# A change to a kernel

A Trainium2 kernel in raw Bass. Each change is traced through the code before it is run; then its result is given, and at the end why.

## The inputs

From the reference program:

~~~python
kernel_name = 'mk_prb_d4_jaxref_r8_3b6b15'
~~~

The reference program's inputs, by name, type and shape:

~~~text
L0_attn_x: float32 [4, 1024, 128]
L0_attn_Wk: float32 [128, 128]
L0_attn_Wv: float32 [128, 128]
L0_attn_Wq: float32 [128, 128]
L0_attn_Wout: float32 [128, 128]
L0_attn_W0: float32 [128, 128]
L0_attn_W1: float32 [128, 128]
L0_attn_Wg_decay: float32 [1, 128]
L0_attn_bg_decay: float32 [1]
L0_attn_Wg_lr: float32 [1, 128]
L0_attn_bg_lr: float32 [1]
L0_attn_Wg_mom: float32 [1, 128]
L0_attn_bg_mom: float32 [1]
L0_ffn_w12: float32 [8, 512, 128]
L0_ffn_w3: float32 [8, 128, 256]
L0_ffn_gate_w: float32 [8, 128]
L1_attn_Wq: float32 [128, 128]
L1_attn_bq: float32 [128]
L1_attn_Wk: float32 [128, 128]
L1_attn_bk: float32 [128]
L1_attn_Wv: float32 [128, 128]
L1_attn_bv: float32 [128]
L1_attn_Wo: float32 [128, 128]
L1_attn_bo: float32 [128]
L1_ffn_w_gate: int32 [384, 128]
L1_ffn_w_up: int32 [384, 128]
L1_ffn_w_down: int32 [128, 384]
L2_attn_ln_g: float32 [128]
L2_attn_ln_b: float32 [128]
L2_attn_mix_w: float32 [128, 1, 3]
L2_attn_mix_b: float32 [128]
L2_attn_Wi: float32 [128, 128]
L2_attn_bi: float32 [128]
L2_attn_Wsin: float32 [128, 32]
L2_attn_bsin: float32 [32]
L2_attn_Wd: float32 [128, 32]
L2_attn_bd: float32 [32]
L2_attn_Wsel: float32 [128, 32]
L2_attn_bsel: float32 [32]
L2_attn_Wso: float32 [32, 128]
L2_attn_bso: float32 [128]
L2_attn_Wg: float32 [128, 128]
L2_attn_bg: float32 [128]
L2_attn_Wout: float32 [128, 128]
L2_attn_bout: float32 [128]
L2_ffn_w_gate: int32 [384, 128]
L2_ffn_w_up: int32 [384, 128]
L2_ffn_w_down: int32 [128, 384]
L3_attn_pos_phases: float32 [2048, 128]
L3_attn_Wpv: float32 [128, 128]
L3_attn_bpv: float32 [128]
L3_attn_Wk: float32 [128, 128]
L3_attn_bk: float32 [128]
L3_attn_Wkv: float32 [128, 128]
L3_attn_bkv: float32 [128]
L3_attn_Wg1: float32 [256, 128]
L3_attn_bg1: float32 [128]
L3_attn_Wg2: float32 [128, 1]
L3_attn_bg2: float32 [1]
L3_attn_Wb1: float32 [128, 64]
L3_attn_bb1: float32 [64]
L3_attn_Wb2: float32 [64, 2]
L3_attn_bb2: float32 [2]
L3_attn_ln_g: float32 [128]
L3_attn_ln_b: float32 [128]
L3_attn_Wo: float32 [128, 128]
L3_attn_bo: float32 [128]
L3_ffn_w_gate: float32 [352, 128]
L3_ffn_w_up: float32 [352, 128]
L3_ffn_w_down: float32 [128, 352]
~~~

## The kernel

This version passes the check below. Parts that the changes do not touch are left out, as marked.

~~~python
import numpy as np
import concourse.bass as bass
from concourse import mybir
from contextlib import ExitStack
D = 128
T = 512
NT = 8
NB = 4
SEQ = 1024
E = 8
EH = 256
FH = 384
# ... lines 13 to 37 left out
def stage(last, names, rounds=1):
    names = names.split()
    plain = [n.rstrip("<>") for n in names]
    early = [i for i, n in enumerate(names) if n.endswith("<")]
    late = [i for i, n in enumerate(names) if n.endswith(">")]
    shift = {p: n.endswith(">") - n.endswith("<") for n, p in zip(names, plain)}
    first = early[0] if early else 0
    base = last + len(names) - first if early else last
    return {"names": plain, "n": len(names), "base": base, "shift": shift, "next": [first],
            "end": base + rounds * len(names) + (late[-1] + 1 if late else 0)}
def step(s, name, then=None):
    i, n = s["names"].index(name), s["n"]
    assert s["next"][0] == i, (name, s["names"][s["next"][0]])
    s["next"][0] = (i + 1) % n if then is None else s["names"].index(then)
    return 1 + (s["next"][0] - i - 1) % n
def done(s, name, t=0):
    return (t + s["shift"][name]) * s["n"] + (s["base"] + 1 + s["names"].index(name))
def free(s, name, t):
    assert s["base"] >= s["n"] * 2
    return done(s, name, t) - s["n"]
START = 60
def build(nc, x_dram, pack_dram, ints_dram, rows_dram, sel_dram, out_dram):
# ... lines 60 to 62 left out
    ctx = ExitStack()
    with ctx:
        def sb(name, shape, dt=f32):
            return ctx.enter_context(nc.sbuf_tensor(name, shape, dt))
        def sem(name):
            return ctx.enter_context(nc.semaphore(name))
        bank = [ctx.enter_context(nc.psum_tensor(f"bank{i}", [128, 512], f32)) for i in range(8)]
        W = sb("W", [128, bounds[-1]])
        IW = sb("IW", [128, 6 * FH], i32)
        ROWS = sb("ROWS", [128, 262])
        SEL = sb("SEL", [128, E * 128], bf16)
        def w(name, a=0, b=None, p=128):
            c, n = at[name]
            return W[0:p, c + a:c + (n if b is None else b)]
        ident, center, mean_col = w("ident"), w("center"), w("mean")
        X = sb("X", [128, NT * T])
        XN = sb("XN", [128, NT * T])
        FW = w("w12", 0, 6 * FH)
        cen = sb("cen", [128, T])
        sq = sb("sq", [128, T])
        nv = sb("nv", [128, 8])
        ny = sb("ny", [128, 8])
        nt = sb("nt", [128, 8])
        xn = [sb("xn0", [128, T]), sb("xn1", [128, T])]
        S = [sb(f"s{i}", [128, T]) for i in range(20)]
# ... lines 88 to 92 left out
        KE = sb("KE", [128, 2, 4, 256])
        KF = sb("KF", [128, 2, 4, 128])
        Q2 = [sb("Q20", [128, T]), sb("Q21", [128, T])]
        KVM = sb("KVM", [128, 3 * 128])
        COS, SIN = w("w3", 0, SEQ), w("w3", SEQ, 2 * SEQ)
        HAL = sb("HAL", [128, SEQ + 2])
        XSH = sb("XSH", [128, SEQ + 1])
        KC = sb("KC", [128, SEQ + 1])
        KS = sb("KS", [128, SEQ + 1])
        QWT = sb("QWT", [128, 2 * QH + 3 * 128])
        QT = w("w12", 6 * FH, 6 * FH + 4 * QH).rearrange("p (a c) -> p a c", a=4)
        QV, QE = (XN[:, i * 4 * QH:(i + 1) * 4 * QH].rearrange("p (a c) -> p a c", a=4) for i in range(2))
        QS = sb("QS", [128, 88])
        QR = sb("QR", [128, 88])
# ... lines 107 to 113 stand in the diff
        def each_tile(names):
            return " ".join(f"{n}.{j}" for j in range(2) for n in names.split())
        def early(names):
            return " ".join(n + "<" for n in names.split())
        ROOT = "n0 n1 n2 n3 n4 n5 n6 n7 n8 n9 n10 n11"
        ROOT2, ROOTG = ROOT.replace("n", "m"), ROOT.replace("n", "g")
        QUANT = "amax scale recip nudge v exp magic sum round out"
        quant = lambda p: " ".join(p + n for n in QUANT.split())
        up = stage(START, "fold")
# ... lines 123 to 130 left out
                                     "g0a g0b g0c w0n w0t fold1 fold2 p1 p2 pick1 pick2 prob hi r1 mid r2 lo identb "
                                     + " ".join(f"p24_{i}" for i in range(NT)))
        half = range(2 * E)
        mp = stage(wp["end"], "u " + " ".join(
            (f"pb{s // 2} " if s % 2 == 0 else "") + f"h{s}" + (f" w{s - 1}" if s else "") for s in half) + " w15", NT)
        ma = stage(wa["end"], "us " + " ".join((f"pb{s // 2} " if s % 2 == 0 else "") + f"sil{s}" for s in half), NT)
        md = stage(wd["end"], " ".join(f"gated{s}" for s in half) + " x", NT)
        ml = stage(START, " ".join(f"weighted{s}" for s in half), NT)
        rp = stage(mp["end"], "qg qu qd")
# ... lines 140 to 149 stand in the diff
        ba = stage(aa["end"], "xs.0 dt.0 dsig.0 st.0 u.0 g.0 sq.0< cens.0< xs.1 dt.1 dsig.1 st.1 u.1 g.1 sq.1< cens.1< "
                   "fs0.0 fs1.0 fs2.0 sq2.0< cens2.0< sq2.1< cens2.1< fs0.1 fs1.1 fs2.1 h.0< c0.0< h.1< c0.1<", NB)
        bd = stage(ad["end"], "drive.0 scan.0 ss.0 drive.1 scan.1 ss.1 fh0.0 " + early(ROOT) + " yu.0 gy.0 bl.0 fh1.0 "
                   "xn.0< fh2.0 xn.1< x.0 fh0.1 yu.1 " + early(ROOT2) + " gy.1 bl.1 fh1.1 xh.0< fh2.1 xh.1< x.1 "
                   "c1.0< c2.0< c1.1< c2.1<", NB)
        bl = stage(al["end"], "xo.0 xo.1", NB)
        cp = stage(bp["end"], "vg bz tc0> tc1> tc2> down> trq gct gcs gu0 gu1 cen< var< spread< gu2 gu3 cen2 var2 spread2 wo "
                              "kv< gin< bh< key< pv< tr<", NT)
        ca = stage(ba["end"], "vgt bwt tq0> tq1> tq2> xqt sq< cens< fs0 fs1 fs2 sq2 cens2 ln fs3 "
# ... lines 159 to 162 left out
        cl = stage(bl["end"], "wc ws rc rs pos tc ts ksum", NT)
        def tile_of(tensor, t):
            return tensor[:, bass.ds(t * T, T)]
        def blk(ap, i):
            return ap[:, i * 128:(i + 1) * 128]
        def centre(pe, P, name, src, then=None):
            pe.matmul(bank[0][:], center, src, start=True, stop=True).then_inc(pe_done, step(P, name, then))
        def variance(pe, P, name, squares, then=None):
            for k, tile in enumerate(squares):
# ... lines 172 to 180 stand in the diff
            pe.wait_ge(dve_done, last)
            centre(pe, P, "cen" + s, src)
            pe.wait_ge(act_done, done(A, "sq" + s, t))
            variance(pe, P, "var" + s, [sq])
            pe.wait_ge(dve_done, done(V, "n11" + s, t))
            spread(pe, P, "spread" + s, 0, then)
        def norm_scalar(act, P, A, t, s="", k="", then=None):
            act.wait_ge(pe_done, done(P, "cen" + k + s, t))
            act.activation(sq[:], bank[0][:], ACT.Square).then_inc(act_done, step(A, "sq" + k + s))
            act.activation(cen[:], bank[0][:], ACT.Copy).then_inc(act_done, step(A, "cens" + k + s, then))
        def root_vector(dve, V, t, src, low, op, s="", r=ROOT, ny=ny, then=None):
# ... lines 192 to 206 left out
        def norm_vector(dve, P, A, V, t, out, name, s="", r=ROOT, k="", then=None):
            dve.wait_ge(pe_done, done(P, "var" + k + s, t))
            root_vector(dve, V, t, bank[1][:, 0:4], 1e-5, ALU.add, s, r)
            dve.wait_ge(pe_done, done(P, "spread" + k + s, t))
            dve.wait_ge(act_done, done(A, "cens" + k + s, t))
            dve.tensor_tensor(out, bank[1][:], cen[:], ALU.mult).then_inc(dve_done, step(V, name + s, then))
        def quantize(dve, V, t, v, n, tmp, scales, recips, out, p, s="", then=None):
# ... lines 214 to 246 left out
        def gradients_tensor(pe):
# ... lines 248 to 253 left out
            def body(t, j, last):
# ... lines 255 to 261 left out
                    centre(pe, gp, "cen", tile_of(X, t + 1))
# ... lines 263 to 297 left out
            centre(pe, gp, "cen", tile_of(X, 0), "var")
# ... lines 299 to 303 left out
        def gradients_scalar(act):
# ... lines 305 to 308 left out
            def body(t, j, last):
                act.wait_ge(pe_done, done(gp, "pre", t))
                act.activation(a1[:], bank[2][:], ACT.Silu).then_inc(act_done, step(ga, "a1", "th" if last else None))
                if not last:
                    act.wait_ge(pe_done, done(gp, "cen", t + 1))
                    act.activation(sq[:], bank[0][:], ACT.Square).then_inc(act_done, step(ga, "sq"))
                act.wait_ge(pe_done, done(gp, "pretok", t))
                act.activation(th[:], bank[3][:], ACT.Tanh, scale=0.5).then_inc(act_done, step(ga, "th"))
                act.activation(a1tok[:], bank[3][:], ACT.Silu).then_inc(act_done, step(ga, "a1tok", "xntok" if last else None))
                if not last:
                    act.activation(cen[:], bank[0][:], ACT.Copy).then_inc(act_done, step(ga, "cens"))
                act.wait_ge(pe_done, done(gp, "xntok", t))
                act.activation(xntok[:], bank[7][:], ACT.Copy).then_inc(act_done, step(ga, "xntok"))
# ... lines 322 to 325 left out
        def gradients_vector(dve):
# ... lines 327 to 332 left out
            def root(t, then=None):
                dve.wait_ge(pe_done, done(gp, "var", t))
                root_vector(dve, gd, t, bank[1][:, 0:4], 1e-5, ALU.add, then=then)
            def product(t, j, then=None):
                dve.wait_ge(pe_done, done(gp, "spread", t))
                dve.wait_ge(act_done, done(ga, "cens", t))
                dve.tensor_tensor(xn[j][:], bank[1][:], cen[:], ALU.mult).then_inc(dve_done, step(gd, "xn", then))
            def save(t, j, then=None):
                dve.wait_ge(dve_done, done(gd, "xn", t))
                dve.tensor_copy(tile_of(XN, t), xn[j][:]).then_inc(dve_done, step(gd, "saved", then))
            def body(t, j, last):
# ... lines 344 to 477 left out
        def before(st, name, s, t, back, n=2 * E):
            return done(st, f"{name}{s - back}", t) if s >= back else free(st, f"{name}{s - back + n}", t)
        def experts_tensor(pe):
            pe.wait_ge(dve_done, done(wd, "p24_7"))
            pe.wait_ge(moe_in, 32)
            with pe.Fori(0, NB) as b:
                for j in range(2):
                    t = b * 2 + j
                    xt = tile_of(XN, t)
                    y = bank[6 + j]
                    def down(s):
# ... lines 489 to 563 left out
        def later_vector(dve):
# ... lines 565 to 587 left out
            dve.tensor_copy(QdT[0:96, 256:384], bank[2][0:96, 256:384]).then_inc(dve_done, step(rd, "qd"))
            dve.memset(HAL[:, 0:1], 0.0).then_inc(dve_done, step(rd, "hal0"))
            dve.memset(HAL[:, SEQ + 1:SEQ + 2], 0.0).then_inc(dve_done, step(rd, "hal1"))
            dve.memset(XSH[:, 0:1], 0.0).then_inc(dve_done, step(rd, "xsh0"))
            dve.memset(KC[:, 0:1], 0.0).then_inc(dve_done, step(rd, "kc0"))
            dve.memset(KS[:, 0:1], 0.0).then_inc(dve_done, step(rd, "ks0"))
            dve.tensor_tensor(smalls[0:64, 16:17], w("l3_Wb2", 0, 1, 64), w("l3_Wb2", 1, 2, 64), ALU.subtract).then_inc(dve_done, step(rd, "wdiff"))
            dve.tensor_scalar(smalls[:, 17:18], w("l2_bg"), 0.5, None, ALU.mult)
            dve.memset(smalls[:, 21:22], 0.5)
            dve.tensor_scalar(Wso4, Wso4, -0.25, None, ALU.mult)
            dve.tensor_scalar(smalls[0:96, 18:19], w("l2_b3", p=96), 0.5, None, ALU.mult)
            dve.tensor_scalar(smalls[:, 19:20], ROWS[:, 3:4], 0.5, None, ALU.mult).then_inc(dve_done, step(rd, "hb"))
# ... lines 600 to 738 stand in the diff
        xs2, dt2, st2 = S[6:8], S[8:10], S[10:12]
        xh2, sig2, ss2 = [S[12], S[18]], Q2, [KE2[:], half_of(XSH, 0)]
        dr2, yu2 = half_of(KS, 0), CT[:]
# ... lines 742 to 751 stand in the diff
                j = int(j)
                second = kind[-1] == "2"
                two = "2" if second else ""
                if kind == "cen" or kind == "cen2":
                    if j:
                        pe.wait_ge(act_done, done(ba, "cens" + two + ".0", b))
                    elif second:
                        pe.wait_ge(act_done, done(ba, "cens.1", b))
                    if second:
                        pe.wait_ge(dve_done, done(bd, f"xn.{j}", b))
                    centre(pe, bp, name, tile_of(XN if second else X, b * 2 + j), then)
                elif kind == "var" or kind == "var2":
                    pe.wait_ge(act_done, done(ba, "sq" + two + ".1", b))
                    variance(pe, bp, name, sq2, then)
                else:
                    if j:
                        pe.wait_ge(dve_done, done(bd, ("xh" if second else "xn") + ".0", b))
                    else:
# ... lines 770 to 786 stand in the diff
                    if j:
                        pe.wait_ge(act_done, done(ba, "g.0", b))
# ... lines 789 to 795 stand in the diff
                    if j == 0:
                        pe.wait_ge(act_done, done(ba, "g.1", b))
                    up(0, s, j, "y" + s)
                    next_norm(("var", "var2")[j])
                    pe.wait_ge(dve_done, done(bd, "ss" + s, b))
                    pe.matmul(bank[5][:], Wso4, ss2[j][low, :], start=True, stop=True).then_inc(pe_done, step(bp, "y" + s))
                    up(1, s, j, "gu2" + s)
                    next_norm(("spread.0", "spread2.0")[j])
                    pe.wait_ge(dve_done, done(bd, "fh0" + s, b))
                    up(2, s, j, "out" + s)
                    next_norm(("spread.1", "spread2.1")[j])
                    pe.wait_ge(dve_done, done(bd, "bl" + s, b))
                    if j:
                        pe.wait_ge(dve_done, done(bd, "x.0", b))
                    pe.matmul(bank[7][:], w("l2_Wout"), bl2[j], start=True, stop=False)\
# ... lines 811 to 821 stand in the diff
            first = "cen.0 cen.1 var spread.0 spread.1 cen2.0 cen2.1 var2 spread2.0 spread2.1 s3.0".split()
            for i in range(10):
                norm(first[i], 0, first[i + 1])
            sequences(pe, body)
        def norm2_tensor(pe, P, A, V, src, t):
            centre(pe, P, "cen2", src)
            pe.wait_ge(act_done, done(A, "sq2", t))
            variance(pe, P, "var2", [sq])
            pe.wait_ge(dve_done, done(V, "m11", t))
            spread(pe, P, "spread2")
        def norm2_scalar(act, P, A, t):
            act.wait_ge(pe_done, done(P, "cen2", t))
# ... lines 834 to 841 left out
        def space_scalar(act):
            def squares(b, k, j, then=None):
                act.wait_ge(pe_done, done(bp, f"cen{k}.{j}", b))
                act.activation(sq2[j], bank[0][:], ACT.Square).then_inc(act_done, step(ba, f"sq{k}.{j}", then and f"cens{k}.{j}"))
                act.activation(cen2[j], bank[0][:], ACT.Copy).then_inc(act_done, step(ba, f"cens{k}.{j}", then))
# ... lines 847 to 854 left out
            def body(b, last):
                for j in range(2):
# ... lines 857 to 861 left out
                    act.wait_ge(act_done, done(ba, "dt" + s, b))
                    act.activation(sig2[j][low, :], dt2[j][low, :], ACT.Identity, bias=smalls[low, 21:22], scale=0.5)\
                       .then_inc(act_done, step(ba, "dsig" + s))
                    act.activation(st2[j][low, :], bank[4][64:96, :], ACT.Tanh, bias=smalls[64:96, 18:19], scale=0.5)\
                       .then_inc(act_done, step(ba, "st" + s))
                    act.wait_ge(pe_done, done(bp, "u" + s, b))
                    act.activation(u2[j][:], bank[2][:], ACT.Tanh, bias=w("l2_bi")).then_inc(act_done, step(ba, "u" + s))
                    act.wait_ge(pe_done, done(bp, "g" + s, b))
                    act.activation(g2[j][:], bank[3][:], ACT.Tanh, bias=smalls[:, 17:18], scale=0.5)\
                       .then_inc(act_done, step(ba, "g" + s, ("xs.1", "fs0.0")[j] if last else None))
                    if not last:
# ... lines 873 to 881 stand in the diff
                if not last:
                    taps(b + 1)
            squares(0, "", 0, "sq.1")
            squares(0, "", 1, "sq2.0")
            squares(0, "2", 0, "sq2.1")
            squares(0, "2", 1, "h.0")
            taps(0, "xs.0")
            sequences(act, body)
        def space_vector(dve):
            def root(b, k, then=None):
                dve.wait_ge(pe_done, done(bp, "var" + k, b))
                root_vector(dve, bd, b, bank[1][:, 0:8], 1e-5, ALU.add, "", ROOT2 if k else ROOT, then=then)
            def product(b, k, j, then=None):
                dve.wait_ge(pe_done, done(bp, f"spread{k}.{j}", b))
                dve.wait_ge(act_done, done(ba, f"cens{k}.{j}", b))
                out = xh2[j][:] if k else tile_of(XN, b * 2 + j)
                dve.tensor_tensor(out, bank[1][:], cen2[j], ALU.mult).then_inc(dve_done, step(bd, ("xh" if k else "xn") + f".{j}", then))
            def taps(b, then=None):
                for j in range(2):
                    tap = lambda k: HAL[:, T * j + k:T * j + k + T]
                    dve.wait_ge(act_done, done(ba, f"c0.{j}", b))
                    dve.scalar_tensor_tensor(MIX[j][:], tap(1), w("l2_mix", 1, 2), MIX[j][:], ALU.mult, ALU.add)\
                       .then_inc(dve_done, step(bd, f"c1.{j}"))
                    dve.wait_ge(dve_done, done(bd, f"c1.{j}", b))
                    dve.wait_ge(act_done, done(ba, "h.1", b))
                    dve.scalar_tensor_tensor(MIX[j][:], tap(2), w("l2_mix", 2, 3), MIX[j][:], ALU.mult, ALU.add)\
# ... lines 908 to 916 stand in the diff
                    if j:
                        dve.wait_ge(dve_done, done(bd, "scan.0", b))
                    dve.scalar_tensor_tensor(dr2[low, :], dt2[j][low, :], 1.0, xs2[j][low, :], ALU.subtract, ALU.mult)\
                       .then_inc(dve_done, step(bd, "drive" + s))
                    dve.wait_ge(dve_done, done(bd, "drive" + s, b))
                    dve.tensor_tensor_scan(STATE[j][low, :], sig2[j][low, :], dr2[low, :], 0.0 if j == 0 else STATE[0][low, T - 1:T],
                                           ALU.mult, ALU.add).then_inc(dve_done, step(bd, "scan" + s))
                    dve.wait_ge(dve_done, done(bd, "scan" + s, b))
                    dve.scalar_tensor_tensor(ss2[j][low, :], st2[j][low, :], 1.0, STATE[j][low, :], ALU.add, ALU.mult)\
                       .then_inc(dve_done, step(bd, "ss" + s))
                for j in range(2):
                    s = f".{j}"
                    xt = tile_of(X, b * 2 + j)
# ... lines 930 to 961 left out
        def space_gpsimd(pool):
            with pool.Fori(0, NB) as b:
                for j in range(2):
                    xt = tile_of(X, b * 2 + j)
# ... lines 966 to 987 left out
        def phase_tensor(pe):
            def norm(t):
                pe.wait_ge(act_done, done(ca, "tq1", t - 2))
                norm_tensor(pe, cp, ca, cd, tile_of(X, t), t, done(cd, "xh", t - 2))
            def project(t, j):
                x_, before_ = XSH[:, shifted(j)], XSH[:, shifted(j, -1)]
# ... lines 994 to 1007 left out
            def down(t, beside=True):
                pe.wait_ge(dve_done, done(cd, "h_out", t))
                for c in range(3):
                    to = (bank[0], bank[1], bank[4])[c]
# ... lines 1012 to 1020 left out
            def body(t, j, first, last):
# ... lines 1022 to 1067 left out
                norm_tensor(pe, cp, ca, cd, tile_of(X, 0), 0, bd["end"], then="kv")
                project(0, 0)
            peeled_rounds(pe, start, body, lambda: down(NT - 1, False))
        def phase_scalar(act):
# ... lines 1072 to 1091 left out
            def body(t, j, first, last):
                def silu(i, then=None):
                    act.wait_ge(pe_done, done(cp, f"gu{i}", t))
                    if i >= 2:
                        act.wait_ge(dve_done, done(cd, f"fh{i - 2}", t))
                    act.activation(fs3[i % 2][:, 0:QH], GB[i % 2][0][:, 0:QH], ACT.Silu).then_inc(act_done, step(ca, f"fs{i}", then))
# ... lines 1098 to 1121 left out
        def phase_vector(dve):
            flat = lambda a: a.rearrange("p a c -> p (a c)")
            def update(t, j):
                xt = tile_of(X, t)
                dve.tensor_tensor(xt, xt, XSH[:, shifted(j)], ALU.add).then_inc(dve_done, step(cd, "xo"))
                dve.wait_ge(dve_done, done(cd, "xo", t))
                dve.wait_ge(pe_done, done(cp, "down", t))
                dve.scalar_tensor_tensor(xt, bank[2][:], w("l3_bo"), xt, ALU.add, ALU.add).then_inc(dve_done, step(cd, "x"))
            def norm(t, j):
                dve.wait_ge(pe_done, done(cp, "tr", t - 1))
                norm_vector(dve, cp, ca, cd, t, XSH[:, shifted(j)], "xn")
            def body(t, j, first, last):
# ... lines 1134 to 1137 left out
                def gated(i):
                    dve.wait_ge(act_done, done(ca, f"fs{i}", t))
                    dve.tensor_tensor(QV[:, i, :], fs3[i % 2][:, 0:QH], GB[i % 2][1][:, 0:QH], ALU.mult)\
                       .then_inc(dve_done, step(cd, f"fh{i}"))
# ... lines 1142 to 1173 left out
                dve.tensor_tensor(bl3[:], bl3[:], bws3[:], ALU.mult).then_inc(dve_done, step(cd, "bd"))
# ... lines 1175 to 1184 left out
        def phase_gpsimd(pool):
            def body(t, j):
# ... lines 1187 to 1329 left out
~~~

## The check

Each version is built for the chip and then run in the instruction-level simulator with its race detector on. The run must end, and the outputs must be finite and agree with the reference within bounds. A version can fail by a data race, a semaphore race, a deadlock, NaN or inf, wrong values, a read of memory that it has not written, or a refusal by the build. The simulator fills memory that was never written with NaN and refuses most reads of bytes that still belong to an earlier tile.

## Change 1, to the kernel above

~~~diff
--- before.py
+++ after.py
@@ -107,7 +107,7 @@
         KE2, CT, bl3, bhs3, qx_tmp = (sb(n, [128, T]) for n in ("KE2", "CT", "bl3", "bhs3", "qx_tmp"))
         STATE = [sb("st0", [128, T]), sb("st1", [128, T])]
         HALFPI = sb("HALFPI", [128, 1])
-        nyg = sb("nyg", [128, 4])
+        nyg = sb("nyg", [128, 8])
         consts_in, x_in, l0_in, moe_in, rest_in, out_stored = (
             sem(n) for n in ("consts_in", "x_in", "l0_in", "moe_in", "rest_in", "out_stored"))
         pe_done, act_done, dve_done, pool_done = (sem(n) for n in ("pe_done", "act_done", "dve_done", "pool_done"))
@@ -140,10 +140,12 @@
         ra = stage(ma["end"], "sin cos")
         rd = stage(md["end"], "deq k0 k1 r0 r1 r2 clip absr " + quant("g_") + " " + quant("u_") + " " + quant("d_")
                    + " qg qu qd hal0 hal1 xsh0 kc0 ks0 wdiff hb hb2 ones")
-        ap = stage(rp["end"], each_tile("cen var spread q k v") + " kvt ks m " + each_tile("ctx z zb gu0 gu1 gu2 down"), NB)
-        aa = stage(ra["end"], each_tile("sq cens qe qr ke") + " " + each_tile("ctx fs0 fs1 fs2"), NB)
-        ad = stage(rd["end"], each_tile(ROOT + " xn qmn kb vb kmn kf") + " kvt ks m "
-                   + each_tile("zr xc xb fh0 fh1 fh2 x"), NB)
+        ap = stage(rp["end"], "q.0 k.0 v.0 q.1 k.1 v.1 cen.0< gu0.0 cen.1< kvt ks gu1.0 z m var< gu2.0 zb.0 ctx.0 spread.0< "
+                   "down.0 spread.1< gu0.1 ctx.1 gu1.1 gu2.1 zb.1 down.1", NB)
+        aa = stage(ra["end"], "qe.0 qr.0 ke.0 qe.1 qr.1 ke.1 sq.0< cens.0< fs0.0 sq.1< cens.1< fs1.0 fs2.0 ctx.0 save.0< "
+                   "fs0.1 ctx.1 fs1.1 save.1< fs2.1", NB)
+        ad = stage(rd["end"], "qmn.0 kb.0 vb.0 kmn.0 qmn.1 kb.1 vb.1 kmn.1 kf.0 kf.1 fh0.0 kvt ks zr m " + early(ROOT)
+                   + " fh1.0 xc.0 xb.0 xn.0< fh2.0 xn.1< x.0 fh0.1 fh1.1 fh2.1 xc.1 xb.1 x.1", NB)
         al = stage(ml["end"], "q.0 q.1", NB)
         bp = stage(ap["end"], "s3.0 u.0 g.0 cen.0< s3.1 u.1 g.1 cen.1< gu0.0 var< y.0 gu1.0 spread.0< gu2.0 spread.1< "
                    "out.0 cen2.0< down.0 cen2.1< gu0.1 var2< y.1 gu1.1 spread2.0< gu2.1 spread2.1< out.1 down.1", NB)
@@ -172,9 +174,9 @@
                 for i in range(4):
                     m = pe.matmul(bank[1][:, 4 * k + i:4 * k + i + 1], blk(tile, i), mean_col, start=True, stop=True)
             m.then_inc(pe_done, step(P, name, then))
-        def spread(pe, P, name, k=0, then=None):
+        def spread(pe, P, name, k=0, then=None, to=bank[1], column=ny):
             for i in range(4):
-                m = pe.matmul(blk(bank[1], i), ny[:, 4 * k + i:4 * k + i + 1].to_broadcast([128, 128]), ident,
+                m = pe.matmul(blk(to, i), column[:, 4 * k + i:4 * k + i + 1].to_broadcast([128, 128]), ident,
                               start=True, stop=True)
             m.then_inc(pe_done, step(P, name, then))
         def norm_tensor(pe, P, A, V, src, t, last, s="", then=None):
@@ -600,139 +602,224 @@
             dve.tensor_scalar(smalls[:, 20:21], ROWS[:, 4:5], ROWS[:, 5:6], 0.5, ALU.subtract, ALU.mult).then_inc(dve_done, step(rd, "hb2"))
             dve.memset(ONES[:], 1.0).then_inc(dve_done, step(rd, "ones"))
         fsil, fh = S[13:15], S[15:18]
-        def ffn_up(pe, P, V, t, layer, c, j, banks, s):
+        def ffn_up(pe, P, layer, c, x_, banks, name, then=None):
             base = (layer - 1) * 3 * FH
-            pe.matmul(banks[0][:], FW[:, base + 128 * c:base + 128 * c + 128], xn[j][:], start=True, stop=True)
-            pe.matmul(banks[1][:], FW[:, base + FH + 128 * c:base + FH + 128 * c + 128], xn[j][:], start=True, stop=True)\
-              .then_inc(pe_done, step(P, f"gu{c}{s}"))
-        def ffn_down(pe, P, V, t, layer, s, start):
+            pe.matmul(banks[0][:], FW[:, base + 128 * c:base + 128 * c + 128], x_, start=True, stop=True)
+            pe.matmul(banks[1][:], FW[:, base + FH + 128 * c:base + FH + 128 * c + 128], x_, start=True, stop=True)\
+              .then_inc(pe_done, step(P, name, then))
+        def ffn_down(pe, P, V, t, layer, s, start, then=None):
             base = (layer - 1) * 3 * FH + 2 * FH
             for c in range(3):
                 pe.wait_ge(dve_done, done(V, f"fh{c}{s}", t))
                 m = pe.matmul(bank[7][:], FW[:, base + 128 * c:base + 128 * c + 128], fh[c][:],
                               start=(start and c == 0), stop=(c == 2))
-            m.then_inc(pe_done, step(P, "down" + s))
-        def ffn_scalar(act, P, A, V, t, c, bank_, s):
+            m.then_inc(pe_done, step(P, "down" + s, then))
+        def ffn_scalar(act, P, A, t, c, gate, s, then=None):
             act.wait_ge(pe_done, done(P, f"gu{c}{s}", t))
-            act.wait_ge(dve_done, done(V, f"fh{c - 2}{s}", t) if c >= 2 else free(V, "x.1", t) if s == ".0" else done(V, "fh2.0", t))
-            act.activation(fsil[c % 2][:], bank_[:], ACT.Silu).then_inc(act_done, step(A, f"fs{c}{s}"))
-        def ffn_vector(dve, A, V, t, c, bank_, s):
+            act.activation(fsil[c % 2][:], gate[:], ACT.Silu).then_inc(act_done, step(A, f"fs{c}{s}", then))
+        def ffn_vector(dve, A, V, t, c, up_, s, then=None):
             dve.wait_ge(act_done, done(A, f"fs{c}{s}", t))
-            dve.tensor_tensor(fh[c][:], fsil[c % 2][:], bank_[:], ALU.mult).then_inc(dve_done, step(V, f"fh{c}{s}"))
-        qmn, qe, qr, kmn, ctxs, xcs = S[0], S[1], S[2], S[3], S[4], S[5]
+            dve.tensor_tensor(fh[c][:], fsil[c % 2][:], up_[:], ALU.mult).then_inc(dve_done, step(V, f"fh{c}{s}", then))
+        def sequences(engine, body):
+            with engine.Fori(0, NB - 1) as b:
+                body(b, False)
+            body(NB - 1, True)
+        qmn, qe, qr, kmn, ctxs, xcs = (S[2 * i:2 * i + 2] for i in range(6))
+        cen1, sq1 = [cen, S[12]], [sq, S[18]]
         kvts, kscol, Ms = KVM[:, 0:128], KVM[:, 256:257], KVM[:, 128:256]
-        F1 = ((bank[4], bank[5]), (bank[6], bank[1]), (bank[4], bank[5]))
+        F1 = ((bank[5], bank[6]), (bank[3], bank[4]), (bank[5], bank[6]))
         def linear_tensor(pe):
-            pe.wait_ge(dve_done, done(rd, "ones"))
-            with pe.Fori(0, NB) as b:
+            def norm(name, b, then=None):
+                if name == "cen.0":
+                    pe.wait_ge(act_done, done(aa, "cens.1", b - 1))
+                elif name == "cen.1":
+                    pe.wait_ge(act_done, done(aa, "cens.0", b))
+                if name == "var":
+                    pe.wait_ge(act_done, done(aa, "sq.1", b))
+                    variance(pe, ap, name, sq1, then)
+                elif name[:3] == "cen":
+                    centre(pe, ap, name, tile_of(X, b * 2 + int(name[-1])), then)
+                else:
+                    pe.wait_ge(dve_done, done(ad, "xn.0" if name == "spread.1" else "n11", b))
+                    spread(pe, ap, name, int(name[-1]), then)
+            def body(b, last):
+                def next_norm(name):
+                    if not last:
+                        norm(name, b + 1)
+                def up(c, j, then=None):
+                    ffn_up(pe, ap, 1, c, tile_of(XN, b * 2 + j), F1[c], f"gu{c}.{j}", then if last else None)
                 for j in range(2):
                     s = f".{j}"
-                    norm_tensor(pe, ap, aa, ad, tile_of(X, b * 2 + j), b,
-                                free(ad, "x.1", b) if j == 0 else done(ad, "kf.0", b), s)
                     pe.wait_ge(dve_done, done(ad, "xn" + s, b))
                     if j:
                         pe.wait_ge(act_done, done(aa, "qr.0", b))
-                        pe.wait_ge(dve_done, done(ad, "vb.0", b))
                     pe.matmul(bank[2][:], w("l1_WqT"), xn[j][:], start=True, stop=True).then_inc(pe_done, step(ap, "q" + s))
+                    pe.wait_ge(dve_done, done(ad, "vb.0", b) if j else done(ad, "xc.1", b - 1))
                     for i in range(4):
                         m = pe.matmul(bank[3 + i // 2][:, 256 * (i % 2):256 * (i % 2) + 256], blk(xn[j], i), w("l1_WkvT"),
                                       start=True, stop=True)
                         if i % 2:
-                            m.then_inc(pe_done, step(ap, "kv"[i // 2] + s))
+                            m.then_inc(pe_done, step(ap, "kv"[i // 2] + s, "gu0.0" if last and j and i == 3 else None))
+                next_norm("cen.0")
+                pe.wait_ge(act_done, done(aa, "save.0", b))
+                up(0, 0, "kvt")
+                next_norm("cen.1")
                 pe.wait_ge(dve_done, done(ad, "kf.1", b))
                 for n in range(8):
-                    m = pe.matmul(bank[5][:, 0:128], KE[:, n // 4, n % 4, 128:256], KF[:, n // 4, n % 4, :],
+                    m = pe.matmul(bank[2][:, 0:128], KE[:, n // 4, n % 4, 128:256], KF[:, n // 4, n % 4, :],
                                   start=(n == 0), stop=(n == 7))
                 m.then_inc(pe_done, step(ap, "kvt"))
                 for n in range(8):
-                    m = pe.matmul(bank[6][:, 0:1], KF[:, n // 4, n % 4, :], w("one"), start=(n == 0), stop=(n == 7))
+                    m = pe.matmul(bank[2][:, 128:129], KF[:, n // 4, n % 4, :], w("one"), start=(n == 0), stop=(n == 7))
                 m.then_inc(pe_done, step(ap, "ks"))
-                pe.wait_ge(dve_done, done(ad, "kvt", b))
-                pe.matmul(bank[7][:, 0:128], kvts, w("l1_WoT"), start=True, stop=True).then_inc(pe_done, step(ap, "m"))
+                up(1, 0)
+                pe.wait_ge(dve_done, done(ad, "ks", b))
+                pe.wait_ge(pool_done, done(al, "q.1", b))
+                for n in range(8):
+                    m = pe.matmul(bank[2][:, 136 + n:137 + n], blk(Q2[n // 4], n % 4), kscol, start=True, stop=True)
+                m.then_inc(pe_done, step(ap, "z"))
+                pe.matmul(bank[2][:, 256:384], kvts, w("l1_WoT"), start=True, stop=True)\
+                  .then_inc(pe_done, step(ap, "m", "gu2.0" if last else None))
+                next_norm("var")
                 for j in range(2):
                     s = f".{j}"
-                    pe.wait_ge(dve_done, done(ad, "m", b))
-                    pe.wait_ge(pool_done, done(al, "q" + s, b))
-                    pe.wait_ge(pool_done, done(al, "q.1", b))
                     if j:
+                        up(0, 1)
+                        pe.wait_ge(act_done, done(aa, "ctx.0", b))
+                        pe.matmul(bank[2][:], Ms, Q2[j][:], start=True, stop=True).then_inc(pe_done, step(ap, "ctx" + s))
                         pe.wait_ge(dve_done, done(ad, "xc.0", b))
-                    pe.matmul(bank[2][:], Ms, Q2[j][:], start=True, stop=True).then_inc(pe_done, step(ap, "ctx" + s))
-                    for i in range(4):
-                        m = pe.matmul(bank[3][:, i:i + 1], blk(Q2[j], i), kscol, start=True, stop=True)
-                    m.then_inc(pe_done, step(ap, "z" + s))
-                    pe.wait_ge(dve_done, done(ad, "zr" + s, b))
-                    for i in range(4):
-                        m = pe.matmul(blk(bank[3], i), ny[:, i:i + 1].to_broadcast([128, 128]), ident, start=True, stop=True)
-                    m.then_inc(pe_done, step(ap, "zb" + s))
-                    if j:
-                        pe.wait_ge(dve_done, done(ad, "x.0", b))
-                    for c in range(3):
-                        if c == 2:
-                            pe.wait_ge(dve_done, done(ad, "fh0" + s, b))
-                        ffn_up(pe, ap, ad, b, 1, c, j, F1[c], s)
-                    ffn_down(pe, ap, ad, b, 1, s, True)
+                        up(1, 1)
+                    pe.wait_ge(dve_done, done(ad, "fh0" + s, b))
+                    up(2, j)
+                    pe.wait_ge(dve_done, done(ad, "zr", b))
+                    pe.wait_ge(dve_done, done(ad, "fh1" + s, b))
+                    spread(pe, ap, "zb" + s, j, to=bank[3], column=nyg)
+                    if j == 0:
+                        pe.wait_ge(dve_done, done(ad, "m", b))
+                        pe.matmul(bank[2][:], Ms, Q2[j][:], start=True, stop=True)\
+                          .then_inc(pe_done, step(ap, "ctx" + s, "down.0" if last else None))
+                        next_norm("spread.0")
+                    pe.wait_ge(dve_done, done(ad, "x.0", b) if j else done(ad, "x.1", b - 1))
+                    ffn_down(pe, ap, ad, b, 1, s, True, "gu0.1" if last and not j else None)
+                    if j == 0:
+                        next_norm("spread.1")
+            pe.wait_ge(dve_done, done(rd, "ones"))
+            first = "cen.0 cen.1 var spread.0 spread.1 q.0".split()
+            for i in range(5):
+                norm(first[i], 0, first[i + 1])
+            sequences(pe, body)
         def linear_scalar(act):
-            with act.Fori(0, NB) as b:
+            def squares(b, j, then=None):
+                act.wait_ge(pe_done, done(ap, f"cen.{j}", b))
+                act.activation(sq1[j][:], bank[0][:], ACT.Square).then_inc(act_done, step(aa, f"sq.{j}"))
+                act.activation(cen1[j][:], bank[0][:], ACT.Copy).then_inc(act_done, step(aa, f"cens.{j}", then))
+            def save(b, j, then=None):
+                act.wait_ge(dve_done, done(ad, f"xn.{j}", b))
+                act.activation(tile_of(XN, b * 2 + j), xn[j][:], ACT.Copy).then_inc(act_done, step(aa, f"save.{j}", then))
+            def body(b, last):
+                def silu(c, j, then=None):
+                    ffn_scalar(act, ap, aa, b, c, F1[c][0], f".{j}", then if last else None)
+                def context(j, then=None):
+                    act.wait_ge(pe_done, done(ap, f"ctx.{j}", b))
+                    act.activation(ctxs[j][:], bank[2][:], ACT.Copy).then_inc(act_done, step(aa, f"ctx.{j}", then if last else None))
                 for j in range(2):
                     s = f".{j}"
-                    norm_scalar(act, ap, aa, b, s)
                     act.wait_ge(dve_done, done(ad, "qmn" + s, b))
-                    act.wait_ge(pool_done, free(al, "q.1", b) if j == 0 else done(al, "q.0", b))
-                    act.activation(qe[:], qmn[:], ACT.Exp).then_inc(act_done, step(aa, "qe" + s))
-                    act.activation(qr[:], bank[2][:], ACT.Relu, bias=w("l1_bq")).then_inc(act_done, step(aa, "qr" + s))
+                    act.activation(qe[j][:], qmn[j][:], ACT.Exp).then_inc(act_done, step(aa, "qe" + s))
+                    act.activation(qr[j][:], bank[2][:], ACT.Relu, bias=w("l1_bq")).then_inc(act_done, step(aa, "qr" + s))
                     act.wait_ge(dve_done, done(ad, "kmn" + s, b))
-                    act.activation(kmn[:], kmn[:], ACT.Exp).then_inc(act_done, step(aa, "ke" + s))
+                    act.activation(kmn[j][:], kmn[j][:], ACT.Exp).then_inc(act_done, step(aa, "ke" + s, "fs0.0" if last and j else None))
+                if not last:
+                    squares(b + 1, 0)
+                silu(0, 0, "fs1.0")
+                if not last:
+                    squares(b + 1, 1)
+                silu(1, 0)
+                silu(2, 0)
+                context(0, "fs0.1")
+                if not last:
+                    save(b + 1, 0)
+                silu(0, 1)
+                context(1)
+                silu(1, 1, "fs2.1")
+                if not last:
+                    save(b + 1, 1)
+                silu(2, 1)
+            squares(0, 0, "sq.1")
+            squares(0, 1, "save.0")
+            save(0, 0, "save.1")
+            save(0, 1, "qe.0")
+            sequences(act, body)
+        def linear_vector(dve):
+            def root(b, then=None):
+                dve.wait_ge(pe_done, done(ap, "var", b))
+                root_vector(dve, ad, b, bank[1][:, 0:8], 1e-5, ALU.add, then=then)
+            def product(b, j, then=None):
+                dve.wait_ge(pe_done, done(ap, f"spread.{j}", b))
+                dve.wait_ge(act_done, done(aa, f"cens.{j}", b))
+                dve.tensor_tensor(xn[j][:], bank[1][:], cen1[j][:], ALU.mult).then_inc(dve_done, step(ad, f"xn.{j}", then))
+            def body(b, last):
+                def gated(c, j, then=None):
+                    ffn_vector(dve, aa, ad, b, c, F1[c][1], f".{j}", then if last else None)
+                def attended(j, then=None):
+                    xt = tile_of(X, b * 2 + j)
+                    dve.wait_ge(pe_done, done(ap, f"zb.{j}", b))
+                    dve.wait_ge(act_done, done(aa, f"ctx.{j}", b))
+                    dve.tensor_tensor(xcs[j][:], bank[3][:], ctxs[j][:], ALU.mult).then_inc(dve_done, step(ad, f"xc.{j}"))
+                    dve.wait_ge(dve_done, done(ad, f"xc.{j}", b))
+                    dve.scalar_tensor_tensor(xt, xcs[j][:], w("l1_bo"), xt, ALU.add, ALU.add)\
+                       .then_inc(dve_done, step(ad, f"xb.{j}", then if last else None))
+                def update(j, then=None):
+                    xt = tile_of(X, b * 2 + j)
+                    dve.wait_ge(pe_done, done(ap, f"down.{j}", b))
+                    dve.wait_ge(dve_done, done(ad, f"xb.{j}", b))
+                    dve.tensor_tensor(xt, xt, bank[7][:], ALU.add).then_inc(dve_done, step(ad, f"x.{j}", then if last else None))
+                bkv = ROWS[:, 6:262].unsqueeze(1).to_broadcast([128, 2, 256])
                 for j in range(2):
                     s = f".{j}"
-                    act.wait_ge(pe_done, done(ap, "ctx" + s, b))
-                    act.wait_ge(dve_done, free(ad, "xc.1", b) if j == 0 else done(ad, "xc.0", b))
-                    act.activation(ctxs[:], bank[2][:], ACT.Copy).then_inc(act_done, step(aa, "ctx" + s))
-                    for c in range(3):
-                        ffn_scalar(act, ap, aa, ad, b, c, F1[c][0], s)
-        def linear_vector(dve):
-            with dve.Fori(0, NB) as b:
-                for j in range(2):
-                    s = f".{j}"
-                    norm_vector(dve, ap, aa, ad, b, xn[j][:], "xn", s)
                     dve.wait_ge(pe_done, done(ap, "q" + s, b))
-                    dve.tensor_scalar(qmn[:], bank[2][:], w("l1_bq"), 0.0, ALU.add, ALU.min).then_inc(dve_done, step(ad, "qmn" + s))
-                    bkv = ROWS[:, 6:262].unsqueeze(1).to_broadcast([128, 2, 256])
+                    dve.tensor_scalar(qmn[j][:], bank[2][:], w("l1_bq"), 0.0, ALU.add, ALU.min).then_inc(dve_done, step(ad, "qmn" + s))
                     for h, n in ((0, "kb"), (1, "vb")):
                         dve.wait_ge(pe_done, done(ap, "kv"[h] + s, b))
                         dve.tensor_tensor(KE[:, j, 2 * h:2 * h + 2, :], bank[3 + h][:].rearrange("p (a c) -> p a c", a=2),
                                           bkv, ALU.add).then_inc(dve_done, step(ad, n + s))
                     dve.wait_ge(dve_done, done(ad, "vb" + s, b))
-                    k4 = kmn[:].rearrange("p (a c) -> p a c", a=4)
-                    dve.tensor_scalar(k4, KE[:, j, :, 0:128], 0.0, None, ALU.min).then_inc(dve_done, step(ad, "kmn" + s))
-                    dve.wait_ge(act_done, done(aa, "ke" + s, b))
-                    dve.scalar_tensor_tensor(KF[:, j, :, :], KE[:, j, :, 0:128], 0.0, k4, ALU.max, ALU.add)\
-                       .then_inc(dve_done, step(ad, "kf" + s))
-                dve.wait_ge(pe_done, done(ap, "kvt", b))
-                dve.tensor_copy(kvts, bank[5][:, 0:128]).then_inc(dve_done, step(ad, "kvt"))
+                    dve.tensor_scalar(kmn[j][:].rearrange("p (a c) -> p a c", a=4), KE[:, j, :, 0:128], 0.0, None, ALU.min)\
+                       .then_inc(dve_done, step(ad, "kmn" + s))
+                for j in range(2):
+                    dve.wait_ge(act_done, done(aa, f"ke.{j}", b))
+                    dve.scalar_tensor_tensor(KF[:, j, :, :], KE[:, j, :, 0:128], 0.0, kmn[j][:].rearrange("p (a c) -> p a c", a=4),
+                                             ALU.max, ALU.add).then_inc(dve_done, step(ad, f"kf.{j}"))
+                gated(0, 0)
                 dve.wait_ge(pe_done, done(ap, "ks", b))
-                dve.tensor_scalar(kscol, bank[6][:, 0:1], 1e-6, None, ALU.add).then_inc(dve_done, step(ad, "ks"))
+                dve.tensor_copy(kvts, bank[2][:, 0:128]).then_inc(dve_done, step(ad, "kvt"))
+                dve.tensor_scalar(kscol, bank[2][:, 128:129], 1e-6, None, ALU.add).then_inc(dve_done, step(ad, "ks"))
                 dve.wait_ge(pe_done, done(ap, "m", b))
-                dve.tensor_copy(Ms, bank[7][:, 0:128]).then_inc(dve_done, step(ad, "m"))
-                for j in range(2):
-                    s = f".{j}"
-                    xt = tile_of(X, b * 2 + j)
-                    dve.wait_ge(pe_done, done(ap, "z" + s, b))
-                    dve.reciprocal(ny[:, 0:4], bank[3][:, 0:4]).then_inc(dve_done, step(ad, "zr" + s))
-                    dve.wait_ge(pe_done, done(ap, "zb" + s, b))
-                    dve.wait_ge(act_done, done(aa, "ctx" + s, b))
-                    dve.tensor_tensor(xcs[:], bank[3][:], ctxs[:], ALU.mult).then_inc(dve_done, step(ad, "xc" + s))
-                    dve.wait_ge(dve_done, done(ad, "xc" + s, b))
-                    dve.scalar_tensor_tensor(xt, xcs[:], w("l1_bo"), xt, ALU.add, ALU.add).then_inc(dve_done, step(ad, "xb" + s))
-                    for c in range(3):
-                        ffn_vector(dve, aa, ad, b, c, F1[c][1], s)
-                    dve.wait_ge(pe_done, done(ap, "down" + s, b))
-                    dve.tensor_tensor(xt, xt, bank[7][:], ALU.add).then_inc(dve_done, step(ad, "x" + s))
+                dve.reciprocal(nyg[:], bank[2][:, 136:144]).then_inc(dve_done, step(ad, "zr"))
+                dve.tensor_copy(Ms, bank[2][:, 256:384]).then_inc(dve_done, step(ad, "m", "fh1.0" if last else None))
+                if not last:
+                    root(b + 1)
+                gated(1, 0)
+                attended(0, "fh2.0")
+                if not last:
+                    product(b + 1, 0)
+                gated(2, 0, "x.0")
+                if not last:
+                    product(b + 1, 1)
+                update(0)
+                for c in range(3):
+                    gated(c, 1)
+                attended(1)
+                update(1)
+            root(0, then="xn.0")
+            product(0, 0, "xn.1")
+            product(0, 1, "qmn.0")
+            sequences(dve, body)
         def linear_gpsimd(pool):
             with pool.Fori(0, NB) as b:
                 for j in range(2):
                     pool.wait_ge(act_done, done(aa, f"qr.{j}", b))
-                    pool.wait_ge(pe_done, free(ap, "down.1", b))
-                    pool.tensor_tensor(Q2[j][:], qe[:], qr[:], ALU.add).then_inc(pool_done, step(al, f"q.{j}"))
+                    pool.tensor_tensor(Q2[j][:], qe[j][:], qr[j][:], ALU.add).then_inc(pool_done, step(al, f"q.{j}"))
         half_of = lambda a, j: a[:, 1 + T * j:1 + T * j + T]
         MIX = [S[0], S[1]]
         u2, g2 = S[2:4], S[4:6]
@@ -742,10 +829,6 @@
         bl2 = [KF[:, j, :, :].rearrange("p a c -> p (a c)") for j in range(2)]
         cen2, sq2 = [cen[:], half_of(KC, 0)], [sq[:], half_of(KC, 1)]
         F2 = ((bank[6], bank[4]), (bank[2], bank[3]), (bank[6], bank[4]))
-        def sequences(engine, body):
-            with engine.Fori(0, NB - 1) as b:
-                body(b, False)
-            body(NB - 1, True)
         def space_tensor(pe):
             def norm(name, b, then=None):
                 kind, j = name.split(".") if "." in name else (name, "0")
@@ -770,17 +853,11 @@
                         pe.wait_ge(dve_done, done(bd, "m11" if second else "n11", b))
                     spread(pe, bp, name, j, then)
             def body(b, last):
-                def after(name, then):
-                    return then if last else None
                 def next_norm(name):
                     if not last:
                         norm(name, b + 1)
                 def up(c, s, j, then=None):
-                    base = 3 * FH
-                    x_ = tile_of(XN, b * 2 + j)
-                    pe.matmul(F2[c][0][:], FW[:, base + 128 * c:base + 128 * c + 128], x_, start=True, stop=True)
-                    pe.matmul(F2[c][1][:], FW[:, base + FH + 128 * c:base + FH + 128 * c + 128], x_, start=True, stop=True)\
-                      .then_inc(pe_done, step(bp, f"gu{c}{s}", after("", then)))
+                    ffn_up(pe, bp, 2, c, tile_of(XN, b * 2 + j), F2[c], f"gu{c}{s}", then if last else None)
                 for j in range(2):
                     s = f".{j}"
                     pe.wait_ge(dve_done, done(bd, "c2" + s, b))
@@ -789,7 +866,7 @@
                     pe.matmul(bank[4][0:96, :], w("l2_W3"), MIX[j][:], start=True, stop=True).then_inc(pe_done, step(bp, "s3" + s))
                     pe.matmul(bank[2][:], w("l2_Wi"), MIX[j][:], start=True, stop=True).then_inc(pe_done, step(bp, "u" + s))
                     pe.matmul(bank[3][:], w("l2_Wg"), MIX[j][:], start=True, stop=True)\
-                      .then_inc(pe_done, step(bp, "g" + s, after("g" + s, ("s3.1", "gu0.0")[j])))
+                      .then_inc(pe_done, step(bp, "g" + s, ("s3.1", "gu0.0")[j] if last else None))
                     next_norm("cen" + s)
                 for j in range(2):
                     s = f".{j}"
@@ -811,11 +888,7 @@
                       .then_inc(pe_done, step(bp, "out" + s, "down.0" if last and not j else None))
                     if j == 0:
                         next_norm("cen2.0")
-                    for c in range(3):
-                        pe.wait_ge(dve_done, done(bd, f"fh{c}{s}", b))
-                        m = pe.matmul(bank[7][:], FW[:, 5 * FH + 128 * c:5 * FH + 128 * c + 128], fh[c][:],
-                                      start=False, stop=(c == 2))
-                    m.then_inc(pe_done, step(bp, "down" + s, "gu0.1" if last and not j else None))
+                    ffn_down(pe, bp, bd, b, 2, s, False, "gu0.1" if last and not j else None)
                     if j == 0:
                         next_norm("cen2.1")
             pe.wait_ge(dve_done, ad["end"])
@@ -873,9 +946,7 @@
                         squares(b + 1, "", j)
                 for j in range(2):
                     for c in range(3):
-                        act.wait_ge(pe_done, done(bp, f"gu{c}.{j}", b))
-                        act.activation(fsil[c % 2][:], F2[c][0][:], ACT.Silu)\
-                           .then_inc(act_done, step(ba, f"fs{c}.{j}", ("fs0.1", "xs.0")[j] if last and c == 2 else None))
+                        ffn_scalar(act, bp, ba, b, c, F2[c][0], f".{j}", ("fs0.1", "xs.0")[j] if last and c == 2 else None)
                     if j == 0 and not last:
                         squares(b + 1, "2", 0)
                         squares(b + 1, "2", 1)
@@ -908,9 +979,7 @@
                        .then_inc(dve_done, step(bd, f"c2.{j}"))
             def body(b, last):
                 def gated(c, s, then=None):
-                    dve.wait_ge(act_done, done(ba, f"fs{c}{s}", b))
-                    dve.tensor_tensor(fh[c][:], fsil[c % 2][:], F2[c][1][:], ALU.mult)\
-                       .then_inc(dve_done, step(bd, f"fh{c}{s}", then if last else None))
+                    ffn_vector(dve, ba, bd, b, c, F2[c][1], s, then if last else None)
                 for j in range(2):
                     s = f".{j}"
                     dve.wait_ge(act_done, done(ba, "st" + s, b))
~~~

### Trace

1. Hunks in order.
- `nyg` grows to [128, 8].
- Stages `ap`, `aa`, `ad` get new name lists with early (`<`) names.
- `spread` gains `to` and `column`.
- `ffn_up`, `ffn_down`, `ffn_scalar`, `ffn_vector` gain `then`; `ffn_scalar` loses its `dve_done` wait; `sequences` moves up.
- `qmn..xcs` become pairs S[0:12]; `cen1=[cen,S[12]]`, `sq1=[sq,S[18]]`; `F1` = banks (5,6), (3,4), (5,6).
- The linear layer is pipelined; kvt, ks, z, m and ctx all go to bank 2; ScalarE `save` writes XN.
- `linear_gpsimd` drops `free(ap,"down.1")`.
- Layer 2 calls the shared helpers.

2. Name order against the `step` asserts. PE body, not last: q.0 k.0 v.0 q.1 k.1 v.1 cen.0 gu0.0 cen.1 kvt ks gu1.0 z m var gu2.0 zb.0 ctx.0 spread.0 down.0 spread.1 gu0.1 ctx.1 gu1.1 gu2.1 zb.1 down.1, the 27 names of `ap`. The last round jumps v.1→gu0.0→kvt, m→gu2.0, ctx.0→down.0→gu0.1, each over early names. The ScalarE and VectorE bodies follow `aa` and `ad` too, with a `then` at each skip. The builder's asserts are met.

3. Counts. With L = `rp["end"]`, first = 6, base = L+21. `done(ap,"cen.0",0)` = −27+L+21+1+6 = L+1. A jump lands the counter just below the named target, so cen.0 with `then` cen.1 adds 2 and gives L+2, which meets L+1 and stays below cen.1's L+3. Only that one increment can meet the wait.

4. First-trip waits with b−1 = −1. `ad` has n = 40, first = 15, base = R+25 with R = `rd["end"]`.
- `done(ad,"xc.1",-1)`: index 37, value R+23. The prologue goes n11 with `then="xn.0"` (index 30) to R+15, xn.0 (then index 32) to R+17, xn.1 (then qmn.0) to R+25. R+23 is met by xn.1 alone.
- `done(ad,"x.1",-1)` = R+25, the same increment.
- `done(aa,"cens.1",-1)`: n = 20, base = A+14, index 10, value −40+A+25 = A−15, already passed once PE holds `rd` "ones" or simply waits for it.
No wait here is unsatisfiable.

5. Bank 2, engine against engine.
- q.0(b) overwrites it after the ScalarE read ctx.1(b−1). PE's zb.1 waited fh1.1, which waited fs1.1, issued after ctx.1 on ScalarE's FIFO queue.
- q.1 waits `qr.0`; qr.0 follows the wait on qmn.0, so the VectorE and ScalarE reads are serial.
- kvt waits `kf.1` ← `ke.1`, after qr.1.
- z waits `done(ad,"ks")`, after both VectorE reads; VectorE waits PE `ks` before either read.
- `zr` and the `Ms` copy wait PE `m`; ctx.0 waits VectorE `m`; ctx.1 waits `aa` ctx.0.
Each handover has its line.

6. Accumulation in bank 2. The Trainium skill ("PSUM — Partial Sum Buffer") says a `first_mm` matmul clears bits over the bank and leaves data. kvt's eight matmuls finish before ks opens; columns 0:128, 128, 136:144 and 256:384 are disjoint, and no group resumes afterwards. The sums stand.

7. Banks 3 and 4.
- k.0(b) waits xc.1(b−1), the last read of bank 3; bank 4's last read fh1.1 precedes it.
- k.1 waits `vb.0`. gu1.0 follows the wait on kf.1, after kb.1 and vb.1.
- zb.0 waits fh1.0 ← fs1.0; gu1.1 waits xc.0; zb.1 waits fh1.1.
All are ordered.

8. Banks 5, 6, 7, 0, 1.
- gu2.j waits fh0.j. gu0.1 follows down.0, which waited fh2.0; gu0.0(b) follows down.1(b−1), which waited fh2.1.
- down.0 waits x.1(b−1), down.1 waits x.0.
- cen.0(b+1) waits cens.1(b); cen.1 waits cens.0.
- var(b+1) overwrites bank 1 after the wait on xn.1(b). spread.0 waits n11, spread.1 waits xn.0.
- cen(b+1) reads X tiles 2b+2 and 2b+3, which this layer has not yet written.

9. The dropped wait in `ffn_scalar`: can ScalarE overwrite `fsil` while VectorE reads it?
- fs2.j writes fsil[0] after gu2.j ← fh0.j. fs0.1 follows gu0.1 ← fh2.0. fs1.1 follows gu1.1 ← zb.0 ← fh1.0. The next round follows down.1.
- Layer 2 already ran without it, and its emitted instructions are unchanged (base 3·FH, down base 5·FH, `start=False`).
- `fh[c]` rewrite: fh0.1 ← fs0.1 ← gu0.1, after down.0.

10. `xn` and XN.
- xn.0(b+1) waits spread.0(b+1), after q and kv(b) on PE. save.0(b) read xn[0]; PE waited `save.0` before gu0.0(b).
- xn.1(b+1) against save.1(b): VectorE waited ke.1(b), issued after it.
- gu0.1(b) reads XN tile 2b+1 with no wait on save.1(b), but PE waited kf.1 ← ke.1(b), later on the same queue. For b = 0 the prologue saves both tiles.
- `cen1`, `sq1`: cens.j(b+1) waits PE cen.j(b+1), after the waits on xn.0(b) and xn.1(b) and after var(b).
- The last earlier user of XN (`QV`, `QE`, experts) lies in left-out lines; save follows the chain from "ones".

11. GpSimd and Q2.
- q.j(b) waits qr.j(b) ← qmn.j ← PE q.j(b), after ctx.1(b−1) on PE, so the dropped wait is implied.
- qe[j] rewrite in round b+1 follows PE q(b+1), after the wait on `al` q.1(b).
- Operands are SBUF only.

12. Same-engine read-after-write on VectorE. The Trainium skill ("VectorE: DVE Perf Modes") warns that consecutive ops need a semaphore.
- xb waits xc; `update` waits xb explicitly; kmn waits vb, which covers kb; kf waits ke ← kmn.
- z reads `kscol` after `ks`; m reads `kvts` after the same wait.
- `nyg` is written by zr(b); zb.1(b−1) precedes PE m(b), which zr waits for. zb.j reads columns 4j..4j+3, matching n = 4j+i. Other uses of `nyg` are left out.
- `ny` rewritten by root(b+1) after var(b+1), after spread.1(b). `root_vector` is left out; layer 2 calls it with eight columns of `nv`, `ny`, `nt`, all [128, 8].

13. Deadlock, middle round. PE z needs VectorE ks ← fh0.0 ← fs0.0 ← cens.0(b+1) ← PE cen.0, earlier. var needs sq.1 ← cen.1. root ← var; fh1.0 ← fs1.0 ← gu1.0. gu2.0 ← fh0.0; zb.0 ← fh1.0; xc.0 ← ScalarE ctx.0 ← fs2.0 ← gu2.0, PE ctx.0. spread.0 ← n11; down.0 ← fh2.0 ← xn.0 ← spread.0; spread.1 ← xn.0; save.0 ← xn.0; fs0.1 ← gu0.1. PE ctx.1 ← ScalarE ctx.0; gu1.1 ← xc.0; fh0.1 ← x.0 ← down.0; save.1 ← xn.1. Every wait points backwards.

14. Exit into layer 2. All three stages end on non-early names, so `end` is reached. `space_tensor` waits `ad["end"]`, and ScalarE's first writes follow cen.0. S[12] and S[18] avoid S[0:12], `fsil` and `fh`.

15. Weighing. No fault certain on any schedule was found. The riskiest new access is gu0.1 reading XN tile 2b+1, closed by `pe.wait_ge(dve_done, done(ad, "kf.1", b))` through ke.1. Residual risk is a race in left-out code around XN or `nyg`, or the detector's view of orders implied through a queue. The forecast is a pass.

Verdict before the run: it passes the check (chance of passing: 73 in 100).

### Result

The version passed the check.

## Why change 1 passed

A near version failed with a data race:

~~~text
PsumBankConflict: PSUM bank conflict (core 0): DVE READ(bank2) and the earlier PE WRITE(bank2) both use PSUM bank 2, partitions 0-31, and nothing orders them: the earlier instruction is PE instruction #944 and engine DVE is only synchronized with PE instructions through #936.
Prior Instruction I-1002 :  PE Matmult out=[dt.float32@bank2_set+128:[[512, 128], [1, 1]]] in=[dt.float32@W_set+265:[[11693, 128], [1, 1]], dt.float32@KF_set+896:[[1024, 128], [1, 128]]] start_tensor_calc=False stop_tensor_calc=True tile_size=(128, 128) tile_position=(0, 0)  update:S[pe_done]++1
[cut]
~~~

From that version to this one (the hunks that bear on the fault; 2 others are left out):

~~~diff
--- before.py
+++ after.py
@@ -791,14 +792,12 @@
                                              ALU.max, ALU.add).then_inc(dve_done, step(ad, f"kf.{j}"))
                 gated(0, 0)
-                dve.wait_ge(pe_done, done(ap, "kvt", b))
+                dve.wait_ge(pe_done, done(ap, "ks", b))
                 dve.tensor_copy(kvts, bank[2][:, 0:128]).then_inc(dve_done, step(ad, "kvt"))
-                dve.wait_ge(pe_done, done(ap, "ks", b))
                 dve.tensor_scalar(kscol, bank[2][:, 128:129], 1e-6, None, ALU.add).then_inc(dve_done, step(ad, "ks"))
-                dve.wait_ge(pe_done, done(ap, "z", b))
-                dve.reciprocal(nyg[:], bank[2][:, 136:144]).then_inc(dve_done, step(ad, "zr", "m" if last else None))
+                dve.wait_ge(pe_done, done(ap, "m", b))
+                dve.reciprocal(nyg[:], bank[2][:, 136:144]).then_inc(dve_done, step(ad, "zr"))
+                dve.tensor_copy(Ms, bank[2][:, 256:384]).then_inc(dve_done, step(ad, "m", "fh1.0" if last else None))
                 if not last:
                     root(b + 1)
-                dve.wait_ge(pe_done, done(ap, "m", b))
-                dve.tensor_copy(Ms, bank[2][:, 256:384]).then_inc(dve_done, step(ad, "m"))
                 gated(1, 0)
                 attended(0, "fh2.0")
~~~

The tight place is bank 2, which now holds kvt (columns 0:128), ks (128), z (136:144) and m (256:384). Before the change, kvt, ks and m sat in banks 5, 6 and 7, so one wait per result was enough. The rule comes from the Trainium skill ("PSUM — Partial Sum Buffer"): two engines on one bank and quadrant collide even at disjoint columns, so the guard is per bank. The message agrees.

The lines that keep it right are `dve.wait_ge(pe_done, done(ap, "ks", b))` ahead of the `kvts` copy, and the wait on `done(ap, "m", b)` ahead of the `nyg` reciprocal. In the other direction, PE waits `done(ad, "ks", b)` before z and `done(ad, "m", b)` before ctx.0.

The near version waited only on `done(ap, "kvt", b)` before `tensor_copy(kvts, bank[2][:, 0:128])`. Its message names a write at `bank2_set+128` from `KF_set+896` with `stop_tensor_calc=True`, the last ks matmul. It is PE #944, with DVE synchronized through #936, a gap equal to the eight ks matmuls. The message gives the reader as a DVE read of bank 2 and cuts off its line; in the diff the `kvts` copy is the only such read between the waits on kvt and on ks. That version's reciprocal waited only on z; if its PE wrote m directly after z, as this version does, that is a second conflict, which the message does not report. This version on a chip: not run.

The trace in hindsight. Step 5 decided it: "VectorE waits PE `ks` before either read" and "`zr` and the `Ms` copy wait PE `m`". The counts recompute: L+1, L+3, R+23, R+25, A−15. Step 15 ranked the XN read by gu0.1 as riskiest, while the near run points to bank 2. Step 10 guessed at earlier XN users in left-out lines; the printed use of `QV` is in `phase_vector`, a later stage. Step 12 rested on the unprinted `root_vector` and other `nyg` uses, and step 9 partly on layer 2's earlier pass. The result settles, for the simulator, the doubts over XN, `nyg` and orders implied through a queue.

To carry over. When a change packs several matmul results into column ranges of one PSUM bank, check that each VectorE or ScalarE read waits for the last matmul that can be in flight to that bank, not just the one that wrote its columns. Check also that the next matmul into the bank waits for that read.
